# A change to a kernel

A Trainium2 kernel in raw Bass. Each change is traced through the code before it is run; then its result is given, and at the end why.

## The inputs

From the reference program:

~~~python
kernel_name = 'mk_flamingo_gated_d1_seqx_r2_a8a510'
~~~

The reference program's inputs, by name, type and shape:

~~~text
x: float32 [2, 2048, 512]
ctx_1024: float32 [2, 154, 512]
g_xattn: float32 [1]
g_ffn: float32 [1]
L0_ffn_gate_w: float32 [8, 512]
L0_ffn_expert_w: float32 [8, 512, 512]
~~~

## The kernel

This version passes the check below. Parts that the changes do not touch are left out, as marked.

~~~python
from contextlib import ExitStack
import concourse.bass as bass
from concourse import mybir
ALU = mybir.AluOpType
ACT = mybir.ActivationFunctionType
F32 = mybir.dt.float32
BF16 = mybir.dt.bfloat16
U32 = mybir.dt.uint32
I32 = mybir.dt.int32
AX = mybir.AxisListType
P = 128
BIG = 1e30
EPS = 1e-5
def flamingo_block(nc, x_d, ctx_d, gx_d, gf_d, gate_d, exp_d, out_d):
    B, T, C = x_d.shape
    S = ctx_d.shape[1]
    E = gate_d.shape[0]
    CH = C // P
    NT = B * T // P
    GT = 4
    NG = NT // GT
    GW = GT * P
    GB = NG // B
    ORDER = [b * GB + g for g in range(GB) for b in range(B)]
    SM = P
    SR = S - SM
    NB = 32
    LN = B * NB
    W = T // NB
    W1 = W + 1
    NS = S + NB - 1
    PAD = NB - 1
    ROWS = S + 2 * PAD
    CS = 16
    NC = -(-NS // CS)
    DR = 3
    RR = 4
    K = 2
    TB = NT // B
    KT = K * TB
    JT = KT + E - 1
    U3 = 3
    assert JT % U3 == 0 and B > 1 and T >= P
    C1 = C + 1
    RINGS = (3, GT)
    slots_d = [nc.dram_tensor(f"slots_in{b}", (JT * P, C1), F32, kind="Internal").ap() for b in range(B)]
    dist_d = nc.dram_tensor("dist_rows", (B, ROWS, T), F32, kind="Internal").ap()
    path_d = nc.dram_tensor("path_rows", (B, ROWS, T), BF16, kind="Internal").ap()
    with ExitStack() as ctx:
        def sb(name, shape, dt=F32):
            return ctx.enter_context(nc.sbuf_tensor(name, shape, dt))
        def sem(name):
            return ctx.enter_context(nc.semaphore(name))
        psum = ctx.enter_context(nc.psum_tensor("psum", [P, 8, 512], F32))
        x = sb("tokens", [P, NT, C])
        big = sb("big", [P, CH, B * T])
        xT = big
        expT = big[:, :, :].rearrange("p c n -> p (c n)").rearrange("p (e c d) -> p e c d", e=E, c=CH)
        prow = sb("prow", [P, 2 * B * T], BF16)
        bbrow = prow[0:1, :].bitcast(F32)
        pmain = prow[:, 0:B * T].rearrange("p (b t) -> p b t", b=B)
        prest = prow[:, B * T:2 * B * T].rearrange("p (b t) -> p b t", b=B)
        flat = x[0:LN, :, :].rearrange("p t c -> p (t c)")
        tab = -(-NS * W1 // 2)
        etab, ntab = (flat[:, k * tab:(k + 1) * tab].bitcast(BF16)[:, 0:NS * W1].rearrange("p (s w) -> p s w", w=W1)
                      for k in range(2))
        dring = flat[:, 2 * tab:2 * tab + DR * CS * W1].rearrange("p (k s w) -> p k s w", k=DR, w=W1)
        rring = sb("rring", [LN, RR, W1])
        mring = sb("mring", [LN, 3, W1])
        shf = sb("shf", [LN, 2, 1])
        gring = sb("gring", [LN, 2, W1], BF16)
        xrow = sb("xrow", [LN, 2, W1], BF16)
        urow = sb("urow", [LN, 2, W], BF16)
        edge = sb("edge", [LN, 1])
        bigtile = prow[32:32 + PAD, :].bitcast(F32)[:, 0:T // 2]
        ident = sb("ident", [P, P])
        ones = sb("ones", [1, P])
        am = sb("am", [P, B, C])
        ar = sb("ar", [P, B, C])
        aT = sb("aT", [P, B, CH, S])
        aam = sb("aam", [P, B])
        aar = sb("aar", [SR, B])
# ... lines 83 to 106 left out
        logit, top, topi, topf = (
            rf[:, k * NT * E:(k + 1) * NT * E].bitcast(U32 if k == 2 else F32)
            .rearrange("p (t e) -> p t e", e=E) for k in range(4))
        N = E * KT
# ... lines 111 to 139 left out
        s_pad = sem("pads_out")
        s_const = sem("consts")
        s_pc = sem("pool_chain")
        s_vc = sem("dve_chain")
        s_ac = sem("act_chain")
# ... lines 145 to 151 left out
        s_std = sem("std")
        s_xn = sem("xn")
        s_bb = sem("bb")
        s_tr = sem("tr")
# ... lines 156 to 165 left out
        s_ro = [sem(f"rest_out{i}") for i in range(2)]
        s_dr = [sem(f"dist_chunk{i}") for i in range(DR)]
        s_row = sem("cost_row")
        s_min = sem("min_shuffle")
        s_tab = sem("tables")
        s_w = [sem(f"expert_in{i}") for i in range(2)]
        s_wt = sem("expert_tr")
        s_wc = sem("expert_copied")
        s_gin = sem("gate_in")
        s_bk = sem("path_step")
        s_g = sem("code")
        s_px = sem("path_x")
        s_pu = sem("path_u")
        s_po = sem("path_out")
        s_pi = sem("path_in")
        s_zero = sem("slots_zeroed")
        s_e = sem("aligned")
        s_x1 = sem("x1")
        s_st = sem("x1_stats")
        s_var = sem("x1_var")
        s_sd2 = sem("x1_std")
        s_rs = sem("x1_rstd")
# ... lines 188 to 214 left out
        out_v = out_d.rearrange("b (g k p) c -> (b g) p k c", k=GT, p=P)
        exp_v = exp_d.rearrange("e (k p) c -> e p k c", p=P)
        def skewed(tensor, b, s0, n):
            base = tensor[b, s0:s0 + n, (NB - 1) * W:NB * W]
            return bass.AP(base.tensor, base.offset, [[T - W, NB], [T, n], [1, W]])
        def tile_of(t):
            return x[:, bass.ds(t, 1), :].rearrange("p o c -> p (o c)")
        def column_of(a, t, j):
            return a[:, bass.ds(t, 1), j:j + 1].rearrange("p o c -> p (o c)")
        def slot_row(b, t, k):
            n = t % RINGS[b] * K + k
            if b or n < GT:
                return rowring[:, n if b else GT + n, :]
            return worktail[:, n - GT, :]
        FIRST_ADDS = 6
        CONSTS = 10
        TR = (0, 1, 5, 6)
        LATE = 4
        LAG = 2
        AR = 3
        GATE_AT = TB + 5
        PATH_CHUNKS = [(148, 185), (111, 148), (74, 111), (37, 74), (0, 37)]
        @block.sync
        def _(sp):
            sp.dma_start(am[:, :, :], ctx_d[:, 0:SM, :].rearrange("b p c -> p b c")).then_inc(s_ctx, 16)
            sp.dma_start(ar[0:SR, :, :], ctx_d[:, SM:S, :].rearrange("b p c -> p b c")).then_inc(s_ctx, 16)
            sp.dma_start(gates[:, 0:1], bass.AP(gx_d.tensor, gx_d.offset, [[0, P], [1, 1]])).then_inc(s_ctx, 16)
            sp.dma_start(gates[:, 1:2], bass.AP(gf_d.tensor, gf_d.offset, [[0, P], [1, 1]])).then_inc(s_ctx, 16)
            for g in ORDER:
                sp.dma_start(x[:, GT * g:GT * g + GT, :], x_v[g]).then_inc(s_x[g], 16)
            sp.dma_start(gw[:, :], gate_d).then_inc(s_gin, 16)
            sp.wait_ge(s_const, CONSTS)
            for b in range(B):
                for r in (0, PAD + S):
# ... lines 249 to 251 left out
            def distances_out(i):
                g = ORDER[i]
                sp.wait_ge(s_dd, i + 1)
                sp.dma_start(dist_d[g // GB, PAD:PAD + SM, (g % GB) * GW:(g % GB + 1) * GW],
                             dst[:, i % 2, :]).then_inc(s_do[i % 2], 16)
            def chunk(k):
                n = min(CS, NS - k * CS)
                for b in range(B):
                    sp.dma_start(dring[b * NB:(b + 1) * NB, k % DR, 0:n, 1:W1],
                                 skewed(dist_d, b, k * CS, n)).then_inc(s_dr[k % DR], 16)
            for i in range(NG - 1):
                distances_out(i)
# ... lines 264 to 271 left out
            rest = 0
            for k in range(1, NC):
                if (k + 1) * CS > SM:
                    while rest < NG:
                        sp.wait_ge(s_rda, rest + 1)
                        sp.dma_start(dist_d[rest // GB, PAD + SM:PAD + S,
                                            (rest % GB) * GW:(rest % GB + 1) * GW],
                                     dst[0:SR, rest % 2, :]).then_inc(s_ro[rest % 2], 16)
                        rest += 1
                    for i in range(2):
                        sp.wait_ge(s_ro[i], 16 * NG // 2)
                if k >= DR:
                    sp.wait_ge(s_row, (k - DR + 1) * CS)
                chunk(k)
            for i, (s0, s1) in enumerate(PATH_CHUNKS):
                sp.wait_ge(s_bk, NS - s0)
                for b in range(B):
                    sp.dma_start(skewed(path_d, b, s0, s1 - s0),
                                 etab[b * NB:(b + 1) * NB, s0:s1, 0:W]).then_inc(s_po, 16)
            sp.wait_ge(s_po, 16 * B * len(PATH_CHUNKS))
            for b in range(B):
                sp.dma_start(pmain[:, b, :], path_d[b, PAD:PAD + SM, :]).then_inc(s_pi, 16)
                for j in range(3):
                    sp.dma_start(prest[j * SR:(j + 1) * SR, b, :],
                                 path_d[b, PAD + SM:PAD + S, :]).then_inc(s_pi, 16)
            for g in range(NG):
                sp.dma_start(x[0:LN, GT * g:GT * g + GT, :], x_v[g][0:LN]).then_inc(s_x[g], 16)
            for g in range(NG):
                sp.wait_ge(s_x1, GT * (g + 1))
                sp.dma_start(out_v[g], x[:, GT * g:GT * g + GT, :]).then_inc(s_out, 16)
            def scattered(b):
                for h in range(RINGS[b]):
                    sp.wait_ge(s_sc[b][h], 16 * K * len(range(h, TB, RINGS[b])))
            def load(b, j, h):
                sp.dma_start(xin[:, h, :], slots_d[b].rearrange("(j p) c -> p j c", p=P)[:, bass.ds(j, 1), :]
                             .rearrange("p o c -> p (o c)")).then_inc(s_xi[h], 16)
            sp.wait_ge(s_e, NT)
# ... lines 309 to 311 left out
            for b in range(B):
# ... lines 313 to 316 left out
                if b + 1 < B:
                    scattered(b + 1)
                    for h in range(U3):
                        sp.wait_ge(s_ye, JT * (b + 1) - U3 + h + 1)
                        load(b + 1, h, h)
        @block.gpsimd
        def _(pool):
            nc.gpsimd.memset(ident[:, :], 0.0).then_inc(s_pc, 1)
            nc.gpsimd.memset(ones[:, :], 1.0).then_inc(s_const, 1)
            nc.gpsimd.memset(zeros[:, :], 0.0).then_inc(s_const, 1)
            nc.gpsimd.iota(iot[:, :], [[1, E]], base=0, channel_multiplier=0,
                           allow_small_or_imprecise_dtypes=True).then_inc(s_const, 1)
            nc.gpsimd.memset(onesq[:, :], 1.0).then_inc(s_pc, 1)
            nc.gpsimd.iota(keep[:, :], [[0, E], [1, KT]], base=0, channel_multiplier=0,
                           allow_small_or_imprecise_dtypes=True).then_inc(s_pc, 1)
            nc.gpsimd.iota(tokens[:, :], [[P, NT]], base=0, channel_multiplier=1).then_inc(s_const, 1)
            nc.gpsimd.iota(full[:, :], [[P, TB]], base=0, channel_multiplier=0,
                           allow_small_or_imprecise_dtypes=True).then_inc(s_const, 1)
            nc.gpsimd.iota(tiles[:, :], [[1, JT]], base=0, channel_multiplier=0,
                           allow_small_or_imprecise_dtypes=True).then_inc(s_const, 1)
            pool.wait_ge(s_pc, 3)
            nc.gpsimd.affine_select(out=earlier[:, :], in_=onesq[:, :], compare_op=ALU.is_gt, fill=0.0, base=0,
                                    pattern=[[1, P]], channel_multiplier=-1).then_inc(s_const, 1)
            nc.gpsimd.tensor_scalar(keep[:, :], keep[:, :], 1.0, None, ALU.min).then_inc(s_const, 1)
            nc.gpsimd.affine_select(out=ident[:, :], in_=ident[:, :], compare_op=ALU.not_equal, fill=1.0, base=0,
                                    pattern=[[-1, P]], channel_multiplier=1).then_inc(s_const, 1)
            pool.wait_ge(s_ctx, 64)
            n = 0
            for a, part, cnt in ((ar, srp, SR), (am, sm, SM)):
                for b in range(B):
                    left = big[0:cnt, CH - 1, 3 * GW:4 * GW]
                    for op in range(5):
                        if op in (0, 2, 4):
                            ins = nc.gpsimd.tensor_copy(part[0:cnt, b, op // 2, :], left if op else a[0:cnt, b, :])
                        else:
                            ins = nc.gpsimd.tensor_tensor(left, a[0:cnt, b, :] if op == 1 else left,
                                                          part[0:cnt, b, op // 2, :], ALU.subtract)
                        ins.then_inc(s_ctxv, 1)
                        n += 1
                        pool.wait_ge(s_ctxv, n)
                if a is ar:
                    for b in range(B):
                        for j in range(3):
                            pool.dma_start(srs[j * SR:(j + 1) * SR, b, :], srp[:, b, j, :]).then_inc(s_rest, 16)
            pool.wait_ge(s_tr, CH * NG)
            pool.wait_ge(s_bb, NT)
            for e in range(E):
                if e >= 2:
                    pool.wait_ge(s_wt, CH * (e - 1))
                pool.dma_start(stage[:, e % 2, :, :], exp_v[e]).then_inc(s_w[e % 2], 16)
            for b in range(B):
                if b:
                    pool.wait_ge(s_zero, 16 * b)
                nc.gpsimd.iota(zeros[:, C:C1].bitcast(U32), [[0, 1]], base=(b + 1) % B * T,
                               channel_multiplier=1).then_inc(s_pad_id, 1)
                pool.wait_ge(s_pad_id, b + 1)
                zero = bass.AP(zeros[:, :].tensor, zeros[:, :].offset, [zeros[:, :].ap[0], [0, JT], [1, C1]])
                pool.dma_start(slots_d[b].rearrange("(j p) c -> p j c", p=P), zero).then_inc(s_zero, 16)
            def scatter(b, t):
                if t == 0:
                    pool.wait_ge(s_slot, b + 1)
                pool.wait_ge(s_xr, K * (b * TB + t + 1))
                for k in range(K):
                    pool.indirect_dma_start(
                        out=slots_d[b][:, :], in_=slot_row(b, t, k), in_offset=None,
                        out_offset=bass.IndirectOffsetOnAxis(ap=slot[:, b, k * TB + t:k * TB + t + 1], axis=0),
                    ).then_inc(s_sc[b][t % RINGS[b]], 16)
            def add(n, h, i):
                pool.wait_ge(s_ye, n + 1)
                if h:
                    pool.wait_ge(s_ys[h - 1], 16 * (i + 1))
                elif i:
                    pool.wait_ge(s_ys[U3 - 1], 16 * i)
                pool.indirect_dma_start(
                    out=out_d.rearrange("b t c -> (b t) c"), in_=yout[:, h, :], in_offset=None,
                    out_offset=bass.IndirectOffsetOnAxis(ap=ids[:, h:h + 1], axis=0), compute_op=ALU.add,
                ).then_inc(s_ys[h], 16)
            pool.wait_ge(s_zero, 16 * B)
            for t in range(TB):
                scatter(0, t)
            pool.wait_ge(s_out, 16 * NG)
            for n in range(B * JT):
                add(n, n % U3, n // U3)
                if FIRST_ADDS <= n < FIRST_ADDS + TB:
                    scatter(1, n - FIRST_ADDS)
            for h in range(U3):
                pool.wait_ge(s_ys[h], 16 * (B * JT // U3))
        @block.vector
        def _(v):
            chain = [0]
            def link(ins):
                chain[0] += 1
                ins.then_inc(s_vc, 1)
                v.wait_ge(s_vc, chain[0])
            v.memset(eps[:, :], EPS).then_inc(s_eps, 1)
            v.memset(bigtile[:, :], BIG).then_inc(s_const, 1)
            link(v.memset(edge[:, :], BIG))
            for b in range(B):
                link(v.memset(edge[b * NB:b * NB + NB - 1, :], 0.0))
            for k in range(3):
                v.memset(mring[:, k, 0:1], BIG)
            link(v.memset(rring[:, RR - 1, :], BIG))
            link(v.tensor_scalar(rring[:, RR - 1, 0:1], edge[:, :], -1.0, BIG, ALU.mult, ALU.add))
            v.memset(urow[:, :, :], 0.0)
            link(v.memset(xrow[:, :, :], 0.0))
            for b in range(B):
                link(v.memset(urow[b * NB:b * NB + 1, 0, W - 1:W], 1.0))
            def stats(i, ks):
                g = ORDER[i]
                v.wait_ge(s_x[g], 16)
                for k in ks:
                    ins = v.bn_stats(st6[:, GT * g + k, :], x[:, GT * g + k, :])
                if ks[-1] == GT - 1:
                    link(ins)
                    for k in range(GT):
                        v.bn_aggr(mv[:, GT * g + k, :], st6[:, GT * g + k, :]).then_inc(s_stat, 1)
            def norm(i):
                g = ORDER[i]
                sl = slice(GT * g, GT * g + GT)
                v.wait_ge(s_std, i + 1)
                link(v.reciprocal(rstd[:, sl], std[:, sl]))
                if i >= 2:
                    v.wait_ge(s_tr, CH * (i - 1))
                    v.wait_ge(s_bb, GT * (i - 1))
                for k in range(GT):
                    t = GT * g + k
                    v.tensor_scalar(stage[:, i % 2, k, :], x[:, t, :], mv[:, t, 0:1], rstd[:, t:t + 1],
                                    ALU.subtract, ALU.mult).then_inc(s_xn, 1)
            def copy(i, c):
                g = ORDER[i]
                v.wait_ge(s_tr, CH * i + c + 1)
                v.tensor_copy(xT[:, c, g * GW:(g + 1) * GW], psum[:, TR[c], :]).then_inc(s_trv, 1)
            def clamp(i):
                g = ORDER[i]
                v.wait_ge(s_d2, i + 1)
                if i >= 2:
                    v.wait_ge(s_dd, i - 1)
                v.tensor_scalar(dsq[:, i % 2, :], psum[:, 2 + i % 2, :], aam[:, g // GB:g // GB + 1], 0.0,
                                ALU.add, ALU.max).then_inc(s_dq, 1)
            first, last = range(GT // 2), range(GT // 2, GT)
            stats(0, first)
# ... lines 458 to 460 left out
            for i in range(NG):
# ... lines 462 to 467 left out
                if i + 1 < NG:
                    norm(i + 1)
                if i >= 1:
                    clamp(i - 1)
            dedge = flat[:, 2 * tab:2 * tab + DR * CS * W1].rearrange("p (n w) -> p n w", w=W1)[:, :, 0]
            v.wait_ge(s_xn, NT)
            link(v.memset(dedge, 0.0))
            v.tensor_scalar(dedge, dedge, edge[:, 0:1], None, ALU.add).then_inc(s_edge, 1)
            v.wait_ge(s_edge, 1)
            left = [min(q + 1, NB - 1) for q in range(NB)]
            right = [max(q - 1, 0) for q in range(NB)]
            def code(s):
                v.scalar_tensor_tensor(gring[:, s % 2, :], etab[:, s, :], 0.5, ntab[:, s, :],
                                       ALU.subtract, ALU.mult).then_inc(s_g, 1)
            for s in range(NS):
                if s == LATE:
                    clamp(NG - 1)
                up = rring[:, (s - 1) % RR, :]
                own = rring[:, s % RR, :]
                if s >= 1:
                    v.wait_ge(s_row, s)
                v.tensor_tensor(mring[:, s % 3, 1:W1], up[:, 0:W], up[:, 1:W1], ALU.min).then_inc(s_min, 1)
                v.stream_shuffle(shf[:, s % 2, :], up[:, W:W1], left).then_inc(s_min, 1)
                v.tensor_tensor(etab[:, s, 0:W], up[:, 0:W], up[:, 1:W1], ALU.is_le)
                if s % CS == 0:
                    v.wait_ge(s_dr[s // CS % DR], 16 * B * (s // CS // DR + 1))
                v.wait_ge(s_min, 2 * s + 2)
                v.tensor_tensor_scan(own, mring[:, s % 3, :], dring[:, s // CS % DR, s % CS, :],
                                     shf[:, s % 2, 0:1], ALU.min, ALU.add).then_inc(s_row, 1)
                if s >= 1:
                    v.tensor_tensor(ntab[:, s - 1, 0:W], up[:, 0:W], mring[:, (s - 1) % 3, 1:W1], ALU.is_ge)
            v.wait_ge(s_row, NS)
            v.tensor_tensor(ntab[:, NS - 1, 0:W], rring[:, (NS - 1) % RR, 0:W], mring[:, (NS - 1) % 3, 1:W1],
                            ALU.is_ge).then_inc(s_tab, 1)
            v.wait_ge(s_tab, 1)
            v.stream_shuffle(etab[:, 0:NS - 1, W:W1], etab[:, 1:NS, 0:1], right).then_inc(s_tab, 1)
            v.stream_shuffle(ntab[:, 0:NS - 1, W:W1], ntab[:, 1:NS, 0:1], right).then_inc(s_tab, 1)
            v.wait_ge(s_tab, 3)
            v.memset(etab[:, NS - 1, W:W1], 0.0)
            link(v.memset(ntab[:, NS - 1, W:W1], 1.0))
            for b in range(B):
                v.memset(etab[b * NB:b * NB + 1, 0:NS - 1, W:W1], 0.0)
                link(v.memset(ntab[b * NB:b * NB + 1, 0:NS - 1, W:W1], 1.0))
            code(NS - 1)
            for n in range(NS):
                s = NS - 1 - n
                if n == 0:
                    v.wait_ge(s_g, 1)
                    v.memset(etab[:, s, W:W1], 0.0).then_inc(s_pu, 1)
                    v.wait_ge(s_pu, 1)
                else:
                    v.wait_ge(s_bk, n)
                    v.wait_ge(s_g, n)
                    v.scalar_tensor_tensor(xrow[:, n % 2, :], etab[:, s + 1, :], 2.0, gring[:, (s + 1) % 2, :],
                                           ALU.mult, ALU.mult).then_inc(s_px, 1)
                if s >= 0 and n >= 0:
                    code(s) if n >= 1 else None
                if n >= 1:
                    v.wait_ge(s_g, n + 1)
                    v.stream_shuffle(etab[:, s, W:W1], etab[:, s + 1, 0:1], right).then_inc(s_pu, 1)
                    v.wait_ge(s_px, n)
                    v.scalar_tensor_tensor(urow[:, n % 2, :], xrow[:, n % 2, 1:W1], 0.0, xrow[:, n % 2, 0:W],
                                           ALU.max, ALU.subtract).then_inc(s_pu, 1)
                    v.wait_ge(s_pu, 2 * n + 1)
                v.tensor_tensor_scan(etab[:, s, 0:W][:, ::-1], ntab[:, s, 1:W1][:, ::-1], urow[:, n % 2, :][:, ::-1],
                                     etab[:, s, W:W1], ALU.is_lt, ALU.max).then_inc(s_bk, 1)
            ln = [0]
            def lnk(ins):
                ln[0] += 1
                ins.then_inc(s_gt, 1)
                v.wait_ge(s_gt, ln[0])
            def add_context(t):
                if t % GT == 0:
                    v.wait_ge(s_x[t // GT], 32)
                v.wait_ge(s_e, t + 1)
                v.scalar_tensor_tensor(x[:, t, :], psum[:, t % AR, :], tgates[:, 0:1], x[:, t, :],
                                       ALU.mult, ALU.add).then_inc(s_x1, 1)
            def second_norm(t):
                if t < NT:
# ... lines 547 to 557 left out
                if 0 <= n < NT:
# ... lines 559 to 561 left out
                    v.tensor_scalar(stage[:, 0, n % GT, :], x[:, n, :], mv[:, n, 0:1], rstd[:, n:n + 1],
                                    ALU.subtract, ALU.mult).then_inc(s_xn2, 1)
            def spread(ap, dims):
                return bass.AP(ap.tensor, ap.offset, [ap.ap[0]] + dims)
            def gating(b):
                ts = slice(b * TB, (b + 1) * TB)
                v.wait_ge(s_lgc, (b + 1) * GB)
                for t in range(b * TB, (b + 1) * TB):
                    ins = v.max(top[:, t, :], logit[:, t, :])
                lnk(ins)
                v.tensor_tensor(sc[:, 0, ts], top[:, ts, 1], top[:, ts, 0], ALU.subtract).then_inc(s_dif, 1)
                for t in range(b * TB, (b + 1) * TB):
                    ins = v.max_index(topi[:, t, :], top[:, t, :], logit[:, t, :])
# ... lines 575 to 581 left out
                before, total = psum[:, 7, 0:N], psum[:, 7, N:2 * N]
                lnk(v.tensor_tensor_scan(upto, keep[:, :], total, 0.0, ALU.mult, ALU.add))
                v.tensor_tensor(place, upto, total, ALU.subtract).then_inc(s_gt, 1)
                ln[0] += 1
                lnk(v.tensor_tensor(more.rearrange("p (e m) -> p e m", e=E),
                                    spread(upto[:, KT - 1:KT], [[KT, E], [0, TB]]),
                                    spread(full[:, 0:1], [[0, E], [1, TB]]), ALU.is_gt))
                lnk(v.tensor_reduce(ntl, more.rearrange("p (e m) -> p e m", e=E), AX.X, ALU.add))
                lnk(v.tensor_tensor_scan(tend[:, :], ntl, zeros[:, 0:E], 0.0, ALU.add, ALU.add))
                lnk(v.tensor_tensor(tbeg[:, :], tend[:, :], ntl, ALU.subtract))
                lnk(v.tensor_tensor(place, place, before, ALU.add))
                lnk(v.scalar_tensor_tensor(place.rearrange("p (e n) -> p e n", e=E),
                                           spread(tbeg[:, 0:1], [[1, E], [0, KT]]), float(P),
                                           place.rearrange("p (e n) -> p e n", e=E), ALU.mult, ALU.add))
                lnk(v.tensor_tensor(place, place, hot[:, :], ALU.mult))
                lnk(v.tensor_reduce(slotf[:, :], place.rearrange("p (e n) -> p n e", e=E), AX.X, ALU.add))
                v.tensor_copy(slot[:, b, :], slotf[:, :]).then_inc(s_slot, 1)
                v.wait_ge(s_gte, b + 1)
                lnk(v.tensor_scalar(sc[:, 2, ts], sc[:, 1, ts], 1.0, None, ALU.add))
                lnk(v.reciprocal(sc[:, 3, ts], sc[:, 2, ts]))
                lnk(v.tensor_scalar(share[:, 0, ts], sc[:, 3, ts], tgates[:, 1:2], None, ALU.mult))
                lnk(v.tensor_tensor(share[:, 1, ts], sc[:, 1, ts], share[:, 0, ts], ALU.mult))
                for k in range(K):
                    lnk(v.tensor_tensor(rsk[:, k, ts], share[:, k, ts], rstd[:, ts], ALU.mult))
                for k in range(K):
                    v.scalar_tensor_tensor(shift[:, k, ts], mv[:, ts, 0], -1.0, rsk[:, k, ts],
                                           ALU.mult, ALU.mult).then_inc(s_shift, 1)
                lnk(v.tensor_tensor(whose[:, :, :], spread(tiles[:, 0:1], [[1, JT], [0, E]]),
                                    spread(tend[0:1, 0:1], [[0, JT], [1, E]]), ALU.is_ge))
                lnk(v.tensor_reduce(owner[:, 0:JT], whose[:, :, :], AX.X, ALU.add))
                v.tensor_scalar(owners[:, b, :], owner[:, 0:JT], float(E - 1), None, ALU.min).then_inc(s_own, 1)
            for t in range(NT + LAG):
                second_norm(t)
# ... lines 615 to 617 left out
            for h in range(RINGS[0]):
                v.wait_ge(s_sc[0][h], 16 * K * len(range(h, TB, RINGS[0])))
            v.wait_ge(s_t2, NT)
            for t in range(TB):
# ... lines 622 to 624 left out
                for k in range(K):
                    to = slot_row(1, t, k)
                    v.tensor_copy(to[:, C:C1].bitcast(U32), tokens[:, n:n + 1])
                    v.tensor_scalar(to[:, 0:C], x[:, n, :], mv[:, n, 0:1], rsk[:, k, n:n + 1],
                                    ALU.subtract, ALU.mult).then_inc(s_xr, 1)
        @block.scalar
        def _(act):
            act.wait_ge(s_ctx, 64)
            for a, aa, n in ((am, aam, SM), (ar, aar, SR)):
                for b in range(B):
                    nc.scalar.activation(dst[0:n, 0, :], a[0:n, b, :], ACT.Square,
                                         accum_out=aa[0:n, b:b + 1]).then_inc(s_ac, 1)
                    act.wait_ge(s_ac, (b + 1) + (B if n == SR else 0))
            nc.scalar.activation(tgates[:, :], gates[:, :], ACT.Tanh).then_inc(s_ac, 1)
            for n in range(2 * B):
                b, r = n % B, n // B
                act.wait_ge(s_aTp, n + 1)
                lo, cnt = (0, SM) if r == 0 else (SM, SR)
                nc.scalar.mul(aT[:, b, :, lo:lo + cnt],
                              psum[:, n % 2, 0:CH * cnt].rearrange("p (c i) -> p c i", c=CH), -2.0).then_inc(s_aT, 1)
            def roots(i):
                g = ORDER[i]
                act.wait_ge(s_stat, GT * (i + 1))
                if i == 0:
                    act.wait_ge(s_eps, 1)
                nc.scalar.activation(std[:, GT * g:GT * g + GT], mv[:, GT * g:GT * g + GT, 1], ACT.Sqrt,
                                     bias=eps[:, 0:1]).then_inc(s_std, 1)
            def squares(i, ks):
                g = ORDER[i]
                for k in ks:
                    act.wait_ge(s_xn, GT * i + k + 1)
                    if i or k:
                        act.wait_ge(s_bb, GT * i + k)
                    nc.scalar.activation(psum[:, 7, :], stage[:, i % 2, k, :],
                                         ACT.Square, accum_out=bb[:, GT * g + k:GT * g + k + 1]).then_inc(s_bb, 1)
            def copy(i, c):
                g = ORDER[i]
                if c == CH - 1 and g == GB + 1:
                    act.wait_ge(s_rest, 16 * 3 * B)
                if c == CH - 1 and g == 3:
                    act.wait_ge(s_ctxv, 5 * 2 * B)
                act.wait_ge(s_tr, CH * i + c + 1)
                nc.scalar.copy(xT[:, c, g * GW:(g + 1) * GW], psum[:, TR[c], :]).then_inc(s_tra, 1)
            def bb_row(i):
                g = ORDER[i]
                act.wait_ge(s_bbp, i + 1)
                nc.scalar.copy(bbrow[:, g * GW:(g + 1) * GW], psum[0:1, 4, :]).then_inc(s_bbr, 1)
            def distances(i):
                act.wait_ge(s_dq, i + 1)
                if i >= 2:
                    act.wait_ge(s_do[i % 2], 16 * (i // 2))
                nc.scalar.activation(dst[:, i % 2, :], dsq[:, i % 2, :], ACT.Sqrt).then_inc(s_dd, 1)
# ... lines 677 to 708 left out
            def root(t):
                act.wait_ge(s_var, t + 1)
                nc.scalar.activation(std[:, t:t + 1], mv[:, t, 1:2], ACT.Sqrt, bias=eps[:, 0:1]).then_inc(s_sd2, 1)
            def shares(b):
                act.wait_ge(s_dif, b + 1)
                ts = slice(b * TB, (b + 1) * TB)
                nc.scalar.activation(sc[:, 1, ts], sc[:, 0, ts], ACT.Exp).then_inc(s_gte, 1)
            def row(t):
                if t == 0:
                    act.wait_ge(s_shift, K)
                if t >= RINGS[0]:
                    act.wait_ge(s_sc[0][t % RINGS[0]], 16 * K * (t // RINGS[0]))
                for k in range(K):
                    to = slot_row(0, t, k)
                    nc.scalar.copy(to[:, C:C1].bitcast(U32), tokens[:, t:t + 1])
                    nc.scalar.activation(to[:, 0:C], x[:, t, :], ACT.Identity, bias=shift[:, k, t:t + 1],
                                         scale=rsk[:, k, t:t + 1]).then_inc(s_xr, 1)
# ... lines 726 to 755 left out
            def copy_in(n, h):
                act.wait_ge(s_yt, n + 1)
                nc.scalar.copy(xinT[:, h, :, :].rearrange("p c n -> p (c n)"), psum[:, h, :]).then_inc(s_yc, 1)
            def copy_out(n, h, added):
                act.wait_ge(s_y, n + 1)
                if added is not None:
                    act.wait_ge(s_ys[h], 16 * added)
                nc.scalar.copy(ids[:, h:h + 1], xin[:, h, C:C1].bitcast(U32))
                nc.scalar.copy(yout[:, h, :], psum[:, 3 + h, :]).then_inc(s_ye, 1)
# ... lines 765 to 778 left out
        def _(pe):
            pe.wait_ge(s_const, CONSTS)
            pe.wait_ge(s_ctx, 64)
            for n in range(2 * B):
# ... lines 783 to 791 left out
            def transposes(i):
                pe.wait_ge(s_xn, GT * (i + 1))
                for c in range(CH):
                    if i:
                        pe.wait_ge(s_trv if c % 2 == 0 else s_tra, 2 * (i - 1) + c // 2 + 1)
                    for k in range(GT):
                        ins = nc.tensor.transpose(psum[:, TR[c], k * P:(k + 1) * P],
                                                  stage[:, i % 2, k, c * P:(c + 1) * P], ident[:, :])
                    ins.then_inc(s_tr, 1)
            def bb_turn(i):
                g = ORDER[i]
                pe.wait_ge(s_bb, GT * (i + 1))
                if i:
                    pe.wait_ge(s_bbr, i)
                for k in range(GT):
                    ins = nc.tensor.transpose(psum[0:1, 4, k * P:(k + 1) * P], bb[:, GT * g + k:GT * g + k + 1],
                                              ident[:, :])
                ins.then_inc(s_bbp, 1)
            def products(g, lo, cnt, bank, done):
                for c in range(CH):
                    nc.tensor.matmul(psum[0:cnt, bank, :], aT[:, g // GB, c, lo:lo + cnt],
                                     xT[:, c, g * GW:(g + 1) * GW], start=(c == 0), stop=False)
                nc.tensor.matmul(psum[0:cnt, bank, :], ones[:, 0:cnt], bbrow[:, g * GW:(g + 1) * GW],
                                 start=False, stop=True).then_inc(done, 1)
            for i in range(NG + 1):
                if i >= 1:
# ... lines 818 to 852 left out
            def align(t):
                b = t // TB
                if t >= AR:
                    pe.wait_ge(s_x1, t - AR + 1)
                cols = slice((t % TB) * P, (t % TB + 1) * P)
                for j in range(3):
                    nc.tensor.matmul(psum[:, t % AR, :], pmain[:, b, cols], sm[:, b, j, :],
                                     start=(j == 0), stop=False)
                nc.tensor.matmul(psum[:, t % AR, :], prest[0:3 * SR, b, cols], srs[:, b, :],
                                 start=False, stop=True).then_inc(s_e, 1)
            def turn2(t):
                pe.wait_ge(s_xn2, t + 1)
                if t >= 2:
                    pe.wait_ge(s_t2c, t - 1)
                for c in range(CH):
                    ins = nc.tensor.transpose(psum[:, 4 + t % 2, c * P:(c + 1) * P],
                                              stage[:, 0, t % GT, c * P:(c + 1) * P], ident[:, :])
                ins.then_inc(s_t2, 1)
            def logits(t):
                pe.wait_ge(s_t2c, t + 1)
                if t % GT == 0 and t:
                    pe.wait_ge(s_ltc, t // GT)
                for c in range(CH):
                    ins = nc.tensor.matmul(psum[0:E, 6, t % GT * P:(t % GT + 1) * P], gwT[:, c, :],
                                           x2T[:, t % 2, c, :], start=(c == 0), stop=(c == CH - 1))
                ins.then_inc(s_lg, 1)
            def logits_turn(g):
                pe.wait_ge(s_ltc, g + 1)
                if g:
                    pe.wait_ge(s_lgc, g)
                for k in range(GT):
                    ins = nc.tensor.transpose(psum[:, 3, k * E:(k + 1) * E], lgT[:, g % 2, k * P:(k + 1) * P],
                                              ident[0:E, 0:E])
                ins.then_inc(s_lt, 1)
            def count(b):
                pe.wait_ge(s_hot, b + 1)
                nc.tensor.matmul(psum[:, 7, 0:N], earlier[:, :], hot[:, :], start=True, stop=True)
                nc.tensor.matmul(psum[:, 7, N:2 * N], onesq[:, :], hot[:, :], start=True, stop=True).then_inc(s_cnt, 1)
            for t in range(AR):
                align(t)
# ... lines 893 to 903 left out
            def turn(n, h, loads):
                pe.wait_ge(s_xi[h], 16 * loads)
                for c in range(CH):
                    ins = nc.tensor.transpose(psum[:, h, c * P:(c + 1) * P], xin[:, h, c * P:(c + 1) * P], ident[:, :])
                ins.then_inc(s_yt, 1)
            def expert(n, h, copied, own):
                pe.wait_ge(s_yc, n + 1)
                if copied is not None:
                    pe.wait_ge(s_ye, copied + 1)
                for c in range(CH):
                    ins = nc.tensor.matmul(psum[:, 3 + h, :], xinT[:, h, c, :],
                                           expT[:, bass.ds(own, 1), c, :].rearrange("p o d -> p (o d)"),
                                           start=(c == 0), stop=(c == CH - 1))
                ins.then_inc(s_y, 1)
            def owned(n):
                return pe.value_load(owners[:, :, :].rearrange("o b j -> o (b j)")[:, bass.ds(n, 1)],
                                     min_val=0, max_val=E - 1)
# ... lines 921 to 940 left out
_INS = ['x', 'ctx_1024', 'g_xattn', 'g_ffn', 'L0_ffn_gate_w', 'L0_ffn_expert_w']
_OUTS = [((2, 2048, 512), 'float32')]
def kernel(**inputs):
# ... lines 944 to 949 left out
    for name in _INS:
        a = _np.ascontiguousarray(inputs[name])
        arrays[f"in_{name}_dram"] = a
        args.append(nc.dram_tensor(f"in_{name}_dram", a.shape, _mybir.dt.from_np(a.dtype), kind="ExternalInput").ap())
    for i, (shape, dtype) in enumerate(_OUTS):
        dt = _mybir.dt.from_np(_np.dtype(dtype))
        args.append(nc.dram_tensor(f"out_{i}_dram", shape, dt, kind="ExternalOutput").ap())
# ... lines 957 to 961 left out
~~~

## The check

Each version is built for the chip and then run in the instruction-level simulator with its race detector on. The run must end, and the outputs must be finite and agree with the reference within bounds. A version can fail by a data race, a semaphore race, a deadlock, NaN or inf, wrong values, a read of memory that it has not written, or a refusal by the build. The simulator fills memory that was never written with NaN and refuses most reads of bytes that still belong to an earlier tile.

## Change 1, to the kernel above

~~~diff
--- before.py
+++ after.py
@@ -28,7 +28,11 @@
     LN = B * NB
     W = T // NB
     W1 = W + 1
+    W3 = W + 3
     NS = S + NB - 1
+    PL = 37
+    APART = 80.0
+    assert NS % PL == 0 and W + 1 < APART
     PAD = NB - 1
     ROWS = S + 2 * PAD
     CS = 16
@@ -61,16 +65,25 @@
         pmain = prow[:, 0:B * T].rearrange("p (b t) -> p b t", b=B)
         prest = prow[:, B * T:2 * B * T].rearrange("p (b t) -> p b t", b=B)
         flat = x[0:LN, :, :].rearrange("p t c -> p (t c)")
-        tab = -(-NS * W1 // 2)
-        etab, ntab = (flat[:, k * tab:(k + 1) * tab].bitcast(BF16)[:, 0:NS * W1].rearrange("p (s w) -> p s w", w=W1)
-                      for k in range(2))
+        tab = (NS * W3 + 2) // 2
+        itab = flat[:, 0:tab].bitcast(BF16)[:, 0:NS * W3].rearrange("p (s w) -> p s w", w=W3)
+        mflat = flat[:, tab:2 * tab].bitcast(BF16)
+        mtab = mflat[:, 0:NS * W3].rearrange("p (s w) -> p s w", w=W3)
         dring = flat[:, 2 * tab:2 * tab + DR * CS * W1].rearrange("p (k s w) -> p k s w", k=DR, w=W1)
+        ohalf = (PL * W3 + 1) // 2
+        oring = [flat[:, 2 * tab + k * ohalf:2 * tab + (k + 1) * ohalf].bitcast(BF16)[:, 0:PL * W3]
+                 .rearrange("p (s w) -> p s w", w=W3) for k in range(2)]
         rring = sb("rring", [LN, RR, W1])
         mring = sb("mring", [LN, 3, W1])
         shf = sb("shf", [LN, 2, 1])
-        gring = sb("gring", [LN, 2, W1], BF16)
-        xrow = sb("xrow", [LN, 2, W1], BF16)
-        urow = sb("urow", [LN, 2, W], BF16)
+        words = sb("words", [LN, 2, W3])
+        counting = sb("counting", [LN, W + 1])
+        columns = sb("columns", [LN, W], BF16)
+        scratch = sb("scratch", [LN, CS, W], BF16)
+        base = sb("base", [LN, 1])
+        leave = sb("leave", [LN, 1])
+        inner = sb("inner", [LN, 1])
+        lane = sb("lane", [LN, 1])
         edge = sb("edge", [LN, 1])
         bigtile = prow[32:32 + PAD, :].bitcast(F32)[:, 0:T // 2]
         ident = sb("ident", [P, P])
@@ -172,10 +185,13 @@
         s_wt = sem("expert_tr")
         s_wc = sem("expert_copied")
         s_gin = sem("gate_in")
-        s_bk = sem("path_step")
-        s_g = sem("code")
-        s_px = sem("path_x")
-        s_pu = sem("path_u")
+        s_bk = sem("path_piece")
+        s_mark = sem("path_marked")
+        s_lane = sem("lane_words")
+        s_go = sem("goes")
+        s_word = sem("word")
+        s_next = sem("neighbour_word")
+        s_fill = sem("entries_filled")
         s_po = sem("path_out")
         s_pi = sem("path_in")
         s_zero = sem("slots_zeroed")
@@ -221,19 +237,21 @@
             return x[:, bass.ds(t, 1), :].rearrange("p o c -> p (o c)")
         def column_of(a, t, j):
             return a[:, bass.ds(t, 1), j:j + 1].rearrange("p o c -> p (o c)")
+        left = [min(q + 1, NB - 1) for q in range(NB)]
+        right = [max(q - 1, 0) for q in range(NB)]
         def slot_row(b, t, k):
             n = t % RINGS[b] * K + k
             if b or n < GT:
                 return rowring[:, n if b else GT + n, :]
             return worktail[:, n - GT, :]
         FIRST_ADDS = 6
-        CONSTS = 10
+        CONSTS = 12
         TR = (0, 1, 5, 6)
         LATE = 4
         LAG = 2
         AR = 3
         GATE_AT = TB + 5
-        PATH_CHUNKS = [(148, 185), (111, 148), (74, 111), (37, 74), (0, 37)]
+        PATH_CHUNKS = [(s, s + PL) for s in range(NS - PL, -1, -PL)]
         @block.sync
         def _(sp):
             sp.dma_start(am[:, :, :], ctx_d[:, 0:SM, :].rearrange("b p c -> p b c")).then_inc(s_ctx, 16)
@@ -284,10 +302,10 @@
                     sp.wait_ge(s_row, (k - DR + 1) * CS)
                 chunk(k)
             for i, (s0, s1) in enumerate(PATH_CHUNKS):
-                sp.wait_ge(s_bk, NS - s0)
+                sp.wait_ge(s_bk, i + 1)
                 for b in range(B):
                     sp.dma_start(skewed(path_d, b, s0, s1 - s0),
-                                 etab[b * NB:(b + 1) * NB, s0:s1, 0:W]).then_inc(s_po, 16)
+                                 itab[b * NB:(b + 1) * NB, s0:s1, 1:W1]).then_inc(s_po, 16)
             sp.wait_ge(s_po, 16 * B * len(PATH_CHUNKS))
             for b in range(B):
                 sp.dma_start(pmain[:, b, :], path_d[b, PAD:PAD + SM, :]).then_inc(s_pi, 16)
@@ -329,12 +347,17 @@
             nc.gpsimd.memset(onesq[:, :], 1.0).then_inc(s_pc, 1)
             nc.gpsimd.iota(keep[:, :], [[0, E], [1, KT]], base=0, channel_multiplier=0,
                            allow_small_or_imprecise_dtypes=True).then_inc(s_pc, 1)
+            nc.gpsimd.iota(counting[:, :], [[1, W + 1]], base=1, channel_multiplier=0,
+                           allow_small_or_imprecise_dtypes=True).then_inc(s_const, 1)
+            nc.gpsimd.iota(lane[:, :], [[0, 1]], base=0, channel_multiplier=1,
+                           allow_small_or_imprecise_dtypes=True).then_inc(s_pc, 1)
             nc.gpsimd.iota(tokens[:, :], [[P, NT]], base=0, channel_multiplier=1).then_inc(s_const, 1)
             nc.gpsimd.iota(full[:, :], [[P, TB]], base=0, channel_multiplier=0,
                            allow_small_or_imprecise_dtypes=True).then_inc(s_const, 1)
             nc.gpsimd.iota(tiles[:, :], [[1, JT]], base=0, channel_multiplier=0,
                            allow_small_or_imprecise_dtypes=True).then_inc(s_const, 1)
-            pool.wait_ge(s_pc, 3)
+            pool.wait_ge(s_pc, 4)
+            nc.gpsimd.tensor_scalar(base[:, :], lane[:, :], 3.0, APART, ALU.mod, ALU.mult).then_inc(s_const, 1)
             nc.gpsimd.affine_select(out=earlier[:, :], in_=onesq[:, :], compare_op=ALU.is_gt, fill=0.0, base=0,
                                     pattern=[[1, P]], channel_multiplier=-1).then_inc(s_const, 1)
             nc.gpsimd.tensor_scalar(keep[:, :], keep[:, :], 1.0, None, ALU.min).then_inc(s_const, 1)
@@ -360,10 +383,39 @@
                             pool.dma_start(srs[j * SR:(j + 1) * SR, b, :], srp[:, b, j, :]).then_inc(s_rest, 16)
             pool.wait_ge(s_tr, CH * NG)
             pool.wait_ge(s_bb, NT)
-            for e in range(E):
+            def weights(e):
                 if e >= 2:
                     pool.wait_ge(s_wt, CH * (e - 1))
                 pool.dma_start(stage[:, e % 2, :, :], exp_v[e]).then_inc(s_w[e % 2], 16)
+            weights(0)
+            weights(1)
+            def along(a):
+                return bass.AP(a.tensor, a.offset, [a.ap[0], [0, NS]])
+            pool.wait_ge(s_xn, NT)
+            pool.wait_ge(s_lane, 1)
+            nc.gpsimd.tensor_copy(itab[:, :, 0], along(leave[:, 0:1]))
+            nc.gpsimd.memset(itab[:, :, W1], 0.0)
+            nc.gpsimd.tensor_copy(itab[:, :, W1 + 1], along(base[:, 0:1]))
+            nc.gpsimd.memset(mtab[:, :, 0], 0.0)
+            nc.gpsimd.tensor_copy(mtab[:, :, W1], along(inner[:, 0:1]))
+            nc.gpsimd.memset(mtab[:, :, W1 + 1], 0.0)
+            nc.gpsimd.memset(mflat[:, NS * W3:NS * W3 + 1], 0.0)
+            for k in range(NC):
+                lo, hi = k * CS, min((k + 1) * CS, NS)
+                if hi < NS - 2:
+                    pool.wait_ge(s_row, hi + 2)
+                else:
+                    pool.wait_ge(s_tab, 1)
+                cols = bass.AP(columns[:, :].tensor, columns[:, :].offset, [columns[:, :].ap[0], [0, hi - lo], [1, W]])
+                goes, left, part = itab[:, lo:hi, 1:W1], mtab[:, lo:hi, 1:W1], scratch[:, 0:hi - lo, :]
+                nc.gpsimd.tensor_tensor(goes, cols, goes, ALU.subtract).then_inc(s_go, 1)
+                pool.wait_ge(s_go, 3 * k + 1)
+                nc.gpsimd.tensor_tensor(part, goes, left, ALU.mult).then_inc(s_go, 1)
+                pool.wait_ge(s_go, 3 * k + 2)
+                nc.gpsimd.tensor_tensor(goes, goes, part, ALU.subtract).then_inc(s_go, 1)
+                pool.wait_ge(s_go, 3 * k + 3)
+                if k + 2 < E:
+                    weights(k + 2)
             for b in range(B):
                 if b:
                     pool.wait_ge(s_zero, 16 * b)
@@ -417,10 +469,19 @@
                 v.memset(mring[:, k, 0:1], BIG)
             link(v.memset(rring[:, RR - 1, :], BIG))
             link(v.tensor_scalar(rring[:, RR - 1, 0:1], edge[:, :], -1.0, BIG, ALU.mult, ALU.add))
-            v.memset(urow[:, :, :], 0.0)
-            link(v.memset(xrow[:, :, :], 0.0))
+            link(v.memset(inner[:, :], 1.0))
             for b in range(B):
-                link(v.memset(urow[b * NB:b * NB + 1, 0, W - 1:W], 1.0))
+                v.memset(inner[b * NB:b * NB + 1, :], 0.0)
+            v.wait_ge(s_const, CONSTS)
+            v.tensor_copy(columns[:, :], counting[:, 1:W + 1])
+            link(v.tensor_scalar(leave[:, :], base[:, :], 2 * APART, -3 * APART, ALU.is_equal, ALU.mult))
+            v.tensor_scalar(leave[:, :], leave[:, :], APART, None, ALU.add).then_inc(s_lane, 1)
+            for k in range(2):
+                v.tensor_scalar(words[:, k, 0:W1], counting[:, :], base[:, 0:1], None, ALU.add)
+            link(v.tensor_copy(words[:, 0, W1 + 1:W3], base[:, :]))
+            for b in range(B):
+                link(v.tensor_copy(words[b * NB:b * NB + 1, 0, W1 + 1:W3], words[b * NB:b * NB + 1, 0, W:W1]))
+            link(v.stream_shuffle(words[:, 0, W1:W1 + 1], words[:, 0, W1 + 1:W3], right))
             def stats(i, ks):
                 g = ORDER[i]
                 v.wait_ge(s_x[g], 16)
@@ -474,11 +535,6 @@
             link(v.memset(dedge, 0.0))
             v.tensor_scalar(dedge, dedge, edge[:, 0:1], None, ALU.add).then_inc(s_edge, 1)
             v.wait_ge(s_edge, 1)
-            left = [min(q + 1, NB - 1) for q in range(NB)]
-            right = [max(q - 1, 0) for q in range(NB)]
-            def code(s):
-                v.scalar_tensor_tensor(gring[:, s % 2, :], etab[:, s, :], 0.5, ntab[:, s, :],
-                                       ALU.subtract, ALU.mult).then_inc(s_g, 1)
             for s in range(NS):
                 if s == LATE:
                     clamp(NG - 1)
@@ -488,49 +544,47 @@
                     v.wait_ge(s_row, s)
                 v.tensor_tensor(mring[:, s % 3, 1:W1], up[:, 0:W], up[:, 1:W1], ALU.min).then_inc(s_min, 1)
                 v.stream_shuffle(shf[:, s % 2, :], up[:, W:W1], left).then_inc(s_min, 1)
-                v.tensor_tensor(etab[:, s, 0:W], up[:, 0:W], up[:, 1:W1], ALU.is_le)
+                v.tensor_tensor(itab[:, s, 1:W1], up[:, 0:W], up[:, 1:W1], ALU.is_le)
                 if s % CS == 0:
                     v.wait_ge(s_dr[s // CS % DR], 16 * B * (s // CS // DR + 1))
                 v.wait_ge(s_min, 2 * s + 2)
                 v.tensor_tensor_scan(own, mring[:, s % 3, :], dring[:, s // CS % DR, s % CS, :],
                                      shf[:, s % 2, 0:1], ALU.min, ALU.add).then_inc(s_row, 1)
                 if s >= 1:
-                    v.tensor_tensor(ntab[:, s - 1, 0:W], up[:, 0:W], mring[:, (s - 1) % 3, 1:W1], ALU.is_ge)
+                    v.tensor_tensor(mtab[:, s - 1, 1:W1], up[:, 0:W], mring[:, (s - 1) % 3, 1:W1], ALU.is_lt)
             v.wait_ge(s_row, NS)
-            v.tensor_tensor(ntab[:, NS - 1, 0:W], rring[:, (NS - 1) % RR, 0:W], mring[:, (NS - 1) % 3, 1:W1],
-                            ALU.is_ge).then_inc(s_tab, 1)
+            v.tensor_tensor(mtab[:, NS - 1, 1:W1], rring[:, (NS - 1) % RR, 0:W], mring[:, (NS - 1) % 3, 1:W1],
+                            ALU.is_lt).then_inc(s_tab, 1)
             v.wait_ge(s_tab, 1)
-            v.stream_shuffle(etab[:, 0:NS - 1, W:W1], etab[:, 1:NS, 0:1], right).then_inc(s_tab, 1)
-            v.stream_shuffle(ntab[:, 0:NS - 1, W:W1], ntab[:, 1:NS, 0:1], right).then_inc(s_tab, 1)
-            v.wait_ge(s_tab, 3)
-            v.memset(etab[:, NS - 1, W:W1], 0.0)
-            link(v.memset(ntab[:, NS - 1, W:W1], 1.0))
-            for b in range(B):
-                v.memset(etab[b * NB:b * NB + 1, 0:NS - 1, W:W1], 0.0)
-                link(v.memset(ntab[b * NB:b * NB + 1, 0:NS - 1, W:W1], 1.0))
-            code(NS - 1)
-            for n in range(NS):
-                s = NS - 1 - n
-                if n == 0:
-                    v.wait_ge(s_g, 1)
-                    v.memset(etab[:, s, W:W1], 0.0).then_inc(s_pu, 1)
-                    v.wait_ge(s_pu, 1)
-                else:
-                    v.wait_ge(s_bk, n)
-                    v.wait_ge(s_g, n)
-                    v.scalar_tensor_tensor(xrow[:, n % 2, :], etab[:, s + 1, :], 2.0, gring[:, (s + 1) % 2, :],
-                                           ALU.mult, ALU.mult).then_inc(s_px, 1)
-                if s >= 0 and n >= 0:
-                    code(s) if n >= 1 else None
-                if n >= 1:
-                    v.wait_ge(s_g, n + 1)
-                    v.stream_shuffle(etab[:, s, W:W1], etab[:, s + 1, 0:1], right).then_inc(s_pu, 1)
-                    v.wait_ge(s_px, n)
-                    v.scalar_tensor_tensor(urow[:, n % 2, :], xrow[:, n % 2, 1:W1], 0.0, xrow[:, n % 2, 0:W],
-                                           ALU.max, ALU.subtract).then_inc(s_pu, 1)
-                    v.wait_ge(s_pu, 2 * n + 1)
-                v.tensor_tensor_scan(etab[:, s, 0:W][:, ::-1], ntab[:, s, 1:W1][:, ::-1], urow[:, n % 2, :][:, ::-1],
-                                     etab[:, s, W:W1], ALU.is_lt, ALU.max).then_inc(s_bk, 1)
+            def whole(table, s0, s1):
+                return table[:, s0:s1, :].rearrange("p s w -> p (s w)")
+            done = 0
+            for k in range(NC):
+                hi = min((k + 1) * CS, NS)
+                if k % 4 == 3 or k == NC - 1:
+                    v.wait_ge(s_go, 3 * (k + 1))
+                    v.tensor_tensor_scan(whole(itab, done, hi), whole(mtab, done, hi), whole(itab, done, hi),
+                                         0.0, ALU.mult, ALU.add).then_inc(s_fill, 1)
+                    done = hi
+            v.wait_ge(s_fill, -(-NC // 4))
+            n = 0
+            for i, (s0, s1) in enumerate(PATH_CHUNKS):
+                met = oring[i % 2]
+                for s in range(s1 - 1, s0 - 1, -1):
+                    now, then = words[:, n % 2, :], words[:, (n + 1) % 2, :]
+                    if n:
+                        v.wait_ge(s_next, n)
+                    v.scalar_tensor_tensor(met[:, s - s0, :], now, now[:, W1 + 1:W3], itab[:, s, :],
+                                           ALU.is_equal, ALU.mult, accum_out=then[:, W1 + 1:W3]).then_inc(s_word, 1)
+                    v.wait_ge(s_word, n + 1)
+                    v.stream_shuffle(then[:, W1:W1 + 1], then[:, W1 + 1:W3], right).then_inc(s_next, 1)
+                    n += 1
+                v.tensor_tensor_scan(whole(itab, s0, s1)[:, ::-1], mflat[:, s0 * W3 + 1:s1 * W3 + 1][:, ::-1],
+                                     whole(met, 0, PL)[:, ::-1], 0.0, ALU.mult, ALU.add).then_inc(s_mark, 1)
+                v.wait_ge(s_mark, i + 1)
+                v.tensor_scalar(itab[:, s0:s1, 1:W1], itab[:, s0:s1, 1:W1], 0.0, None,
+                                ALU.not_equal).then_inc(s_bk, 1)
+            v.wait_ge(s_bk, len(PATH_CHUNKS))
             ln = [0]
             def lnk(ins):
                 ln[0] += 1
~~~

### Trace

1. Hunks in order.
- Shapes: W=64, W1=65, W3=67, NS=185 (the old PATH_CHUNKS end there), PL=37, APART=80, CS=16, NC=12.
- `flat`: `itab`, `mtab`, `mflat` replace `etab`, `ntab`; `oring` lies over `dring`. New tiles: `words`, `counting`, `columns`, `scratch`, `base`, `leave`, `inner`, `lane`.
- Semaphores: s_bk changes meaning; s_mark, s_lane, s_go, s_word, s_next, s_fill are new; s_g, s_px, s_pu go.
- `left`, `right` move outward; CONSTS becomes 12; the path DMA reads `itab[..., 1:W1]`.
- Pool: two iotas, `base`, edge columns, 12 conversion pieces, and expert loads spread among them.
- Vector: constants and initial words, `itab`/`mtab` compares, fill scans, word walk, mark scans, `not_equal`.

2. Layout. tab=(12395+2)//2=6198 words, so `mflat` has 12396 bf16 elements. The extra index 12395 exists. `dring` occupies words 12396 to 15516 of 16384 (NT=32, C=512). `oring` needs 2·1240=2480 words, inside the 3120 of `dring`. Tile growth is 2988−776=2212 bytes per partition; a whole total cannot be formed from the printed lines.

3. Does CONSTS count correctly? Pool increments: ones, zeros, iot, counting, tokens, full, tiles, base, earlier, keep, ident: 11. Vector `bigtile` gives 12. It is issued before the new `v.wait_ge(s_const, CONSTS)`, and no Pool increment waits on Vector. `pool.wait_ge(s_pc, 4)` matches ident, onesq, keep, lane. Closed.

4. Are constants written before use? `base` and `counting` precede Vector through s_const. `leave` is linked before its in-place add, which raises s_lane. `columns` and `inner` are earlier in the same Vector FIFO; Pool waits s_lane before reading them. `words[0]` columns 0:65 precede a link; slot 66 is copied and linked, lanes 0 and 32 receive base+65, and slot 65 is shuffled and linked. `words[1]` receives columns 0:65 here and slots 65 and 66 from the first walk step. No byte is read unset.

5. Do the edge writes collide with x? Pool waits `s_xn` 32, the last normalization read of x. Vector writes columns 1 to 64; Pool writes 0, 65, 66: disjoint bytes. `mflat[12395]` is also written. The compares fill every other table byte.

6. Does Pool read finished rows? `mtab[s-1]` is written after the scan of step s. For k=0, hi=16: `mtab[15]` follows the scan that makes s_row 17; the wait is 18, raised by a later instruction on the same Vector queue, so it covers that write. For k=10, hi=176: wait 178. For k=11, hi=185: `s_tab` 1, on the write of `mtab[184]`. Each dependent Pool operation waits s_go 3k+1, 3k+2, 3k+3, including before `scratch` is reused. The Trainium skill's GPSIMD page warns that consecutive Pool instructions do not synchronize the cores. Here each core's partitions stay its own, and the waits stand as well. The unincremented edge writes precede s_go on every core, and an instruction completes only when all eight are done.

7. Can spreading the weights deadlock? 2N must fit a 512-column bank, N=32E, so E≤8; weights 2 to 7 are issued by k=5, after s_row 98. Chunks below k=8 do not take the rest-distance branch in sp, so rows up to 128 do not need it. Stage reuse keeps `s_wt`, and weights 0 and 1 still follow s_tr and s_bb. The expert transposes themselves are left out; no printed cycle appears. Zeroing the slots merely moves later, with its waits.

8. Fill scans: k=3, 7, 11 give rows 0–64, 64–128, 128–185 with s_go 12, 24, 36. `s_fill` reaches 3=ceil(12/4). Each row starts with mtab=0, so the 0.0 initial value is harmless. Input and output coincide element for element in one ascending scan. Is the converted entry right? A stay-in-row mark has goes zero and carries the entry from the left; otherwise it is column word minus the diagonal bit, 1 to 65. Index 0 carries `leave`; index 65 carries index 64 if inner=1; index 66 is base. All values are at most 160 in magnitude, exact in bf16, and 225 at most as fp32 words.

9. Walk. Step n compares each word with `now[66]`; index 66 always matches and adds base, so the sum is base plus the local entry. At s=184 lanes 0 and 32 have base+65, matching index 64, the last column; all others are idle at base. Leaving lane q gives base+leave, which is 80 from 0, 160 from 80, 0 from 160: the base of lane q+1. At the next step lane q+1 sees it in slot 65 equal to its idle word, and takes index 64's entry. The skew puts the same matrix row of q+1 one step earlier in s, so the timing agrees. A diagonal into index 0 takes one further step, also agreeing. Could a false match occur? Ranges 0–65, 80–145, 160–225 are disjoint and neighbouring lanes differ modulo 3. Lanes 0 and 32 shuffle from themselves and always match slot 65, but inner=0 makes that entry 0. Closed.

10. Walk ordering: n=0 has its linked initial words; n=1 waits s_next 1; n=184 waits 184. Each shuffle waits s_word n+1, after the accumulator result. The alternate word buffer was read at a step already counted. First `oring` use follows s_fill and all `dring` reads; reuse at i=2 follows s_mark. No overlap remains.

11. Marks: in reverse, mark_j=met_j+m_(j+1)·mark_(j+1). Row ends stop at index 0; the last row reads the zeroed element 12395. A matched entry is nonzero (1–65, 80, −160), so `not_equal` gives 1. Index 65 passes to 64 for inner lanes. Chunks of 37 begin at 148, 111, 74, 37, 0; s_bk 1 to 5 follows each conversion, and sp waits i+1. Later steps touch other `itab` rows. x is reloaded only after s_po, hence after every table read.

12. Are operands legal? The new Pool operands are all SBUF. Vector's two-input instructions start at partition 0, in the same quadrant, or use the same lane start for the initial copies. The accumulator destination is fp32. bf16 scans with add carry exact small values; the Trainium skill does not say that an fp32-internal scan with bf16 output is refused.

13. Forecast: a pass. The riskiest new access is Pool rewriting `itab` rows during the distance walk; `pool.wait_ge(s_row, hi + 2)` closes it, with s_tab for the final piece. The remaining doubt is unseen space and builder checks on the new scan and accumulator forms.

Verdict before the run: it passes the check (chance of passing: 78 in 100).

### Result

The version was refused by the build.

~~~text
AssertionError: tensor_scalar on nc.gpsimd: op0=mod and op1=mult must each be one of bypass, add, subtract, mult, max, min, is_equal, is_gt, is_ge, is_le, is_lt, the Pool engine's TENSOR_SCALAR op set (neuron-cc: NCC_IXCG966 "Instruction engine check failed (Pool)"; a bit-vector op pair is a Vector-engine-only form there, NCC_IBIR766). not_equal and the bit-vector ops run on nc.vector.tensor_scalar; divide, pow, mod and abs_max on neither engine's tensor_scalar
  line 1011, in kernel: flamingo_block(nc, *args)
  line 340, in flamingo_block: @block.gpsimd
  line 360, in _: nc.gpsimd.tensor_scalar(base[:, :], lane[:, :], 3.0, APART, ALU.mod, ALU.mult).then_inc(s_const, 1)
~~~

## Trying a fix

The message refuses line 360, the Pool `tensor_scalar` that writes `base`: its op0 is `mod`, which is outside the Pool set it lists, and it adds that `mod` and `divide` run on neither engine's `tensor_scalar`. Change 1 added that line; step 12 of the trace checked where Pool's operands lie, not the operations. Moving the line to Vector would not help. A repair has to give `base` the value 80 times the lane number modulo 3 with permitted operations. The lanes are 0 to 63, so taking away 48, 24, 12, 6 and 3 in turn, each only where the remainder is at least that large, leaves 0, 1 or 2. Pool already holds `lane`, and `leave` is free until Vector's wait for `CONSTS`. No other printed line uses `mod`; `not_equal` in `tensor_scalar` is on Vector, where the message allows it.

~~~diff
--- before.py
+++ after.py
@@ -358,5 +358,10 @@
                            allow_small_or_imprecise_dtypes=True).then_inc(s_const, 1)
             pool.wait_ge(s_pc, 4)
-            nc.gpsimd.tensor_scalar(base[:, :], lane[:, :], 3.0, APART, ALU.mod, ALU.mult).then_inc(s_const, 1)
+            for i, m in enumerate((48.0, 24.0, 12.0, 6.0, 3.0)):
+                nc.gpsimd.tensor_scalar(leave[:, :], lane[:, :], m, m, ALU.is_ge, ALU.mult).then_inc(s_pc, 1)
+                pool.wait_ge(s_pc, 2 * i + 5)
+                nc.gpsimd.tensor_tensor(lane[:, :], lane[:, :], leave[:, :], ALU.subtract).then_inc(s_pc, 1)
+                pool.wait_ge(s_pc, 2 * i + 6)
+            nc.gpsimd.tensor_scalar(base[:, :], lane[:, :], APART, None, ALU.mult).then_inc(s_const, 1)
             nc.gpsimd.affine_select(out=earlier[:, :], in_=onesq[:, :], compare_op=ALU.is_gt, fill=0.0, base=0,
                                     pattern=[[1, P]], channel_multiplier=-1).then_inc(s_const, 1)
~~~

Every operation in the patch is in the message's Pool set, and the small integers are exact. `s_pc` runs from 4 to 14 with a wait after each increment, `s_const` still reaches 12, and no tile is added. Vector writes `leave` only after that count, so the borrowed tile is safe. The build stopped early, so later forms are untested: the walk's `accum_out`, the reversed scans and the races in the rewritten tables. Chance of passing: 72 in 100.

The patched version passed the check.

The run confirms the cause: the build accepts the patched version, which has not run on a chip, and the outputs agree with the reference. The patch cures the fault and gives up no part of the change. It puts ten more Pool instructions, each followed by a wait, ahead of `base`, so everything that waits for `CONSTS` comes after them. The `accum_out` walk and the scans passed only together; neither was tested alone.

## Why change 1 failed

The rule that decides is the one in the message: both operations of a `tensor_scalar` on `nc.gpsimd` must belong to the set it lists for Pool, whatever memory the operands lie in. Before the change, the printed Pool code had a single `tensor_scalar`, on `keep`, with `ALU.min` and no second operation, so the rule was met there. The remainder by 3 is needed only by the new word walk.

On a chip. The build refuses this version, so no program exists and nothing reaches a chip.

The trace in hindsight. Step 12 went wrong. It passed the new Pool operands with "are all SBUF", which tests memory but not whether the engine has the operation. Step 3 counted the `base` instruction among the eleven Pool increments without looking at its operations. The line itself was printed, with `ALU.mod` as first operation, and no other printed `tensor_scalar` uses it. The printed code could only raise the question; the operation set itself stands in the message.

The arithmetic of step 9 assumed that `base` holds 80 times the lane number modulo 3, which the failing version never got to compute. The patched version supplies that value and passed with it. Step 13 forecast a pass, and its remaining doubt named unseen space and the new scan and accumulator forms, not this line.

To carry over. When a change adds an arithmetic instruction on Pool, check each ALU operation against that instruction's set on that engine as well as the operand's memory; `ALU.mod` is in no `tensor_scalar` set, on Pool or Vector.
